# A change to a kernel

A Trainium2 kernel in Tile for eight cores. Each change is traced through the code before it is run; then its result is given, and at the end why.

## The inputs

From the reference program:

~~~python
kernel_name = 'mk_decoder_preln_d1_seqx_r4_babcd8'
~~~

The reference program's inputs, by name, type and shape, before any split over the cores:

~~~text
x: bfloat16 [2, 1024, 256]
ctx_768: bfloat16 [2, 77, 192]
L0_attn_Wq: bfloat16 [256, 256]
L0_attn_Wk: bfloat16 [256, 256]
L0_attn_Wv: bfloat16 [256, 256]
L0_attn_Wo: bfloat16 [256, 256]
L0_attn_pek: bfloat16 [513, 16]
L0_attn_pev: bfloat16 [513, 16]
L0_xattn_Wq: bfloat16 [256, 1024]
L0_xattn_Wk: bfloat16 [192, 1024]
L0_xattn_Wv: bfloat16 [192, 1024]
L0_xattn_Wo: bfloat16 [1024, 256]
L0_xattn_bo: bfloat16 [256]
L0_ffn_wg: bfloat16 [256, 8]
L0_ffn_W: bfloat16 [8, 256, 256]
L0_ffn_b: bfloat16 [8, 256]
~~~

## The kernel

This version passes the check below. Parts that the changes do not touch are left out, as marked.

~~~python
import contextlib
import concourse.bass as bass
import concourse.tile as tile
from concourse import mybir
from concourse.bass import AP
BF = mybir.dt.bfloat16
F32 = mybir.dt.float32
U32 = mybir.dt.uint32
ALU = mybir.AluOpType
ACTF = mybir.ActivationFunctionType
AX = mybir.AxisListType
NEG = -1.0e30
def input_shard_spec():
    return {
        "x": ("core_a", None, None),
        "ctx_768": ("core_a", None, None),
    }
def sap(t, off, dims):
    return AP(t.tensor, t.offset + off, [list(t.ap[0])] + [list(d) for d in dims])
def raw(t):
    return t.tensor if hasattr(t, "tensor") else t
def kernel(tc, ins, outs):
# ... lines 23 to 26 left out
    D = 256
    groups = [list(range(8))]
    with contextlib.ExitStack() as es:
        cst = es.enter_context(tc.tile_pool(name="cst", bufs=1))
        wrk = es.enter_context(tc.tile_pool(name="wrk", bufs=2))
        drm = es.enter_context(tc.tile_pool(name="drm", bufs=1, space=bass.MemoryType.DRAM))
        psA = es.enter_context(tc.tile_pool(name="psA", bufs=1, space=bass.MemoryType.PSUM))
        rot = {"S": 0, "T": 0, "D": 0, "L": 0}
        held = set()
        def turn(k, n):
            v = rot[k]
            while k == "S" and v in held:
                v = (v + 1) % n
            rot[k] = (v + 1) % n
            return v
        def bank(b, dt=F32):
            return psA.tile([128, 512 if dt is F32 else 1024], dt, tag="b%d%s" % (b, "f" if dt is F32 else "h"),
                            name="bk%d" % b, offset=2048 * b)
        def two(s):
            return psA.tile([128, 1024], F32, tag="two%d" % s, name="two%d" % s, offset=4096 * s)
        def ps2():
            return two(turn("S", 3))
        def pair(hold=False):
            s = turn("S", 3)
            if hold:
                held.add(s)
            return bank(2 * s), bank(2 * s + 1)
        def pst():
            return bank(6 + turn("T", 2), BF)
        def pst32():
            return bank(6 + turn("T", 2))
        def pd():
            return two(turn("D", 2))
        spare = [4, 5, 6, 7]
        def pl32():
            return bank(spare[turn("L", len(spare))])
        def plb():
            return bank(spare[turn("L", len(spare))], BF)
        ET = mybir.EngineType
# ... lines 66 to 68 left out
        att_cm = tc.tile_pool(name="att", bufs=1)
# ... lines 70 to 72 left out
        def load(name, shp, src, eng=None):
            t = cst.tile(shp, BF, name=name)
            return t, (eng or nc.sync).dma_start(out=t[:], in_=src)
        pek = ins["L0_attn_pek"]
        pev = ins["L0_attn_pev"]
        x_own = cst.tile([128, 2, D], BF, name="x_own")
        def load_own(a, eng, jj):
            eng.dma_start(out=x_own[:, a, :], in_=AP(raw(x), (jj * 16 + 512 * a) * D, [[64 * D, 8], [D, 16], [1, D]]))
# ... lines 81 to 83 left out
        x_all = cst.tile([128, 8, D], BF, name="x_all")
        xflat = x[0, :, :]
        def load_x(hf):
            nc.sync.dma_start(out=x_all[:, 4 * hf:4 * hf + 4, :],
                              in_=xflat[512 * hf:512 * hf + 512, :].rearrange("(t p) d -> p t d", p=128))
        load_x(0)
        load_x(1)
        PK = drm.tile([400, 16], BF, name="PK")
        nc.sync.dma_start(out=PK[0:63, :], in_=AP(raw(pek), 0, [[0, 63], [1, 16]]))
        nc.sync.dma_start(out=PK[63:391, :], in_=pek[0:328, :])
        wqT = cst.tile([128, 2, D], BF, name="wqT")
        nc.sync.dma_start_transpose(out=wqT[:], in_=ins["L0_attn_Wq"][:, :])
        wkT = cst.tile([128, 2, D], BF, name="wkT")
        nc.sync.dma_start_transpose(out=wkT[:], in_=ins["L0_attn_Wk"][:, :])
        T2 = cst.tile([128, 384], BF, name="T2")
# ... lines 99 to 101 left out
        pev0h, _ = load("pev0h", [128, 1], AP(raw(pev), 0, [[0, 8], [1, 16], [1, 1]]))
        def sel(out, base, pattern, mult, op, fill=0.0):
            nc.gpsimd.affine_select(out=out, in_=out, compare_op=op, fill=fill, base=base, pattern=pattern,
                                    channel_multiplier=mult)
        Qbd = att.tile([128, 2, 16, 16, 8], BF, name="Qbd")
        Qrl = att.tile([128, 2, 2, 16, 8, 8], BF, name="Qrl")
        def mm2(out, lhsT, rhs, start, stop=True):
            for z in range(2):
                nc.tensor.matmul(out=out[64 * z:64 * z + 64], lhsT=lhsT[:, 64 * z:64 * z + 64], rhs=rhs, start=start,
                                 stop=stop, skip_group_check=True)
        def mm1(out, lhsT, rhs, start, stop=True):
            nc.tensor.matmul(out=out, lhsT=lhsT, rhs=rhs, start=start, stop=stop, skip_group_check=True)
        def tr2(out, in_):
            for z in range(2):
                nc.tensor.transpose(out=out[64 * z:64 * z + 64], in_=in_[:, 64 * z:64 * z + 64], identity=ident[:])
        idX = cst.tile([128, 8, 8, 16], BF, name="idX")
        warm = cst.tile([128, 512], BF, name="warm")
        nc.vector.memset(warm[:], 0.0)
        ident = cst.tile([128, 128], BF, name="ident")
# ... lines 121 to 126 left out
        e16 = cst.tile([128, 16], F32, name="e16")
        nc.vector.reduce_sum(out=e16[:], in_=sap(ident, 0, [[1, 16], [16, 8]]), axis=AX.X)
        f8 = cst.tile([128, 8], F32, name="f8")
        nc.vector.reduce_sum(out=f8[:], in_=sap(ident, 0, [[16, 8], [1, 16]]), axis=AX.X)
        bmask = cst.tile([128, 8], BF, name="bmask")
        nc.gpsimd.memset(bmask[:], 1.0)
        mstrip = cst.tile([128, 112], BF, name="mstrip")
# ... lines 134 to 137 left out
        cmask = cst.tile([128, 64], BF, name="cmask")
        nc.gpsimd.tensor_copy(out=cmask[:], in_=mstrip[:, bass.ds(48 - 16 * jj_p, 64)])
        pek0c = cst.tile([128, 1], F32, name="pek0c")
        pek0f = cst.tile([128, 1], F32, name="pek0f")
        nc.gpsimd.tensor_copy(out=pek0f[:], in_=pek0h[:])
        nc.gpsimd.tensor_scalar(out=pek0c[:], in0=pek0f[:], scalar1=0.25, scalar2=None, op0=ALU.mult)
        rm3 = cst.tile([128, 8, 16], F32, name="rm3")
        nc.gpsimd.memset(rm3[:], 1.0)
        sel(rm3[:], 0, [[-1, 8], [-8, 16]], 1, ALU.is_equal)
        rmask = cst.tile([128, 8], F32, name="rmask")
        rowsel = cst.tile([128, 16], BF, name="rowsel")
# ... lines 149 to 151 left out
        zt = cst.tile([128, 16], BF, name="zt")
        nc.gpsimd.memset(zt[:], 0.0)
        DV = drm.tile([512, 16], BF, name="DV")
        nc.gpsimd.dma_start(out=DV[0:128, :], in_=zt[:])
        nc.gpsimd.dma_start(out=DV[384:512, :], in_=zt[:])
        dpev = cst.tile([128, 2, 16], BF, name="dpev")
        Tp = cst.tile([128, 2, 320], BF, name="Tp")
        k2 = cst.tile([128, 8, 154], BF, name="k2")
        woC = cst.tile([128, 4, 256], BF, name="woC")
        eps = cst.tile([128, 1], F32, name="eps")
        nc.vector.memset(eps[:], 1e-5)
        wps = ps2()
        def keep_warm(n):
            for k in range(8 * n):
                nc.tensor.matmul(out=wps[:, 0:64], lhsT=warm[:, 0:128], rhs=warm[:, 0:64], start=True, stop=True)
# ... lines 167 to 169 left out
        NP = 6
        ring = [att.tile([128, 1024], BF, name="P%d" % k) for k in range(NP)]
        Pb = []
        for t, (hh, i) in enumerate(seq):
            n, nb = 64 * (i + 1), (i + 2) // 2
            if T0 <= t < T1 and (hh == 0 or i % 2):
                P = ring[t % NP]
            else:
                P = att.tile([128, nb * 128], BF, name="Q%d" % t)
# ... lines 179 to 181 left out
        def ln_sum(xin, t):
            s6 = wrk.tile([128, 6], F32, tag="bnst", name="bnst", bufs=4)
            nc.vector.bn_stats(out=s6[:], in_=xin[:, t, :])
            return s6
        def ln_var(s6, t, mv):
            nc.vector.bn_aggr(out=mv[:, t, :], in_=s6[:])
        def ln_stat(xin, t, mv):
            ln_var(ln_sum(xin, t), t, mv)
        def ln_rstd(t0, t1, mv, rstd):
            lnv = wrk.tile([128, 8], F32, tag="lnv", name="lnv")
            nc.scalar.activation(out=lnv[:, t0:t1], in_=mv[:, t0:t1, 1], func=ACTF.Ln, bias=eps[:])
            nc.scalar.activation(out=rstd[:, t0:t1], in_=lnv[:, t0:t1], func=ACTF.Exp, scale=-0.5)
        def ln_apply(o, i, mean, rstd):
            nc.vector.tensor_scalar(out=o, in0=i, scalar1=mean, scalar2=rstd, op0=ALU.subtract, op1=ALU.mult)
        def transpose_x(xn, t0, m, xT, ev):
            p = pst()
            for ic in range(2):
                for t in range(m):
                    nc.tensor.transpose(out=p[:, (ic * m + t) * 128:(ic * m + t + 1) * 128],
                                        in_=xn[:, t0 + t, ic * 128:(ic + 1) * 128], identity=ident[:])
            ev(out=xT[:, :, t0 * 128:(t0 + m) * 128],
               in_=p[:, 0:2 * m * 128].rearrange("p (c t) -> p c t", c=2))
        mvo = cst.tile([128, 2, 2], F32, name="mvo")
        rso = cst.tile([128, 2], F32, name="rso")
        xo = cst.tile([128, 2, D], BF, name="xo")
        mva = cst.tile([128, 8, 2], F32, name="mva")
        rsa = cst.tile([128, 8], F32, name="rsa")
        nma = cst.tile([128, 8], F32, name="nma")
        xa = cst.tile([128, 8, D], BF, name="xa")
        xaT = cst.tile([128, 2, 1024], BF, name="xaT")
        xoT = cst.tile([128, 2, 256], BF, name="xoT")
        qT = cst.tile([128, 2, 256], BF, name="qT")
        kT = cst.tile([128, 2, 1024], BF, name="kT")
        def hot(p, n):
            for _ in range(n):
                nc.tensor.matmul(out=p[:, 0:512], lhsT=warm[:, 0:128], rhs=warm[:], start=True, stop=True)
        def transpose_g(t0):
            p = pst()
            for ic in range(2):
                for t in range(2):
                    tr2(p[:, (ic * 2 + t) * 128:(ic * 2 + t + 1) * 128], xa[:, t0 + t, ic * 128:(ic + 1) * 128])
            nc.scalar.copy(out=xaT[:, :, t0 * 128:(t0 + 2) * 128],
                           in_=p[:, 0:512].rearrange("p (c t) -> p c t", c=2))
            yield
        def apply_x(t, act=False):
            if act:
                nc.scalar.activation(out=xa[:, t, :], in_=x_all[:, t, :], func=ACTF.Identity,
                                     bias=nma[:, t:t + 1], scale=rsa[:, t:t + 1])
            else:
                ln_apply(xa[:, t, :], x_all[:, t, :], mva[:, t, 0:1], rsa[:, t:t + 1])
        def negmean_x(t0, t1):
            n = t1 - t0
            nc.vector.scalar_tensor_tensor(out=nma[:, t0:t0 + n], in0=mva[:, t0:t0 + n, 0], scalar=-1.0,
                                           in1=rsa[:, t0:t0 + n], op0=ALU.mult, op1=ALU.mult)
        def keys(hh, k0, k1, heat=0):
            pk = pst32()
            hot(pk, heat)
            for ic in range(2):
                mm2(pk[:, 0:k1 - k0], wkT[:, ic, hh * 128:(hh + 1) * 128], xaT[:, ic, k0:k1], ic == 0, ic == 1)
            yield
            nc.scalar.activation(out=kT[:, hh, k0:k1], in_=pk[:, 0:k1 - k0], func=ACTF.Identity, bias=pek0c[:], scale=0.25)
        def q_block(hh, i0, i1, eng):
            eng.tensor_tensor(out=Qbd[:, hh, i0:i1].rearrange("p i r h -> p (i r) h"),
                              in0=sap(qT, hh * 256 + i0 * 16, [[1, 16 * (i1 - i0)], [0, 8]]),
                              in1=sap(bmask, 0, [[0, 16 * (i1 - i0)], [1, 8]]), op=ALU.mult)
        def q_rel(h0, ps):
            for h in range(h0, h0 + 4):
                mm2(ps[:, (h - h0) * 256:(h - h0 + 1) * 256], idX[:, h].rearrange("p a b -> p (a b)"), qT[:, 0, :], True)
        def q_mask(h0, i0, i1):
            n = i1 - i0
            for rho in range(2):
                nc.vector.tensor_tensor(out=Qrl[:, rho, 0, i0:i1, :, h0:h0 + 4],
                                        in0=sap(qr[h0 // 4], i0 * 16 + rho * 8, [[16, n], [1, 8], [256, 4]]),
                                        in1=sap(bmask, 7, [[0, n], [-1, 8], [0, 4]]), op=ALU.mult)
# ... lines 256 to 289 left out
        nc.scalar.copy(out=qT[:].rearrange("p a b -> p (a b)"), in_=pq[:])
# ... lines 291 to 321 left out
        PT = att.tile([128, 9 * 16, 128], BF, name="PT")
        Ls = [cst.tile([128, 16], F32, name="Ls%d" % hh) for hh in range(2)]
        rsb = cst.tile([128, 16, 4, 16], BF, name="rsb")
        csb = cst.tile([128, 2, 2, 256], BF, name="csb")
        vsb = cst.tile([128, 8 * 256 + 32], BF, name="vsb")
        gbuf = cst.tile([128, 6 * 256 + 32], BF, name="gbuf")
        st = {}
        def pt_at(hh, kb, i):
            return (kb * 16 + i if hh == 0 else (8 - kb) * 16 + 15 - i) * 128
        def half():
            if "half" in st:
                return st.pop("half")
            s = turn("S", 3)
            st["half"] = 2 * s + 1
            return 2 * s
        def scores(t, heat=0):
            hh, i = seq[t]
            n = 64 * (i + 1)
            if n <= 512:
                b = half()
                S = bank(b)
            else:
                b = None
                S = ps2()
# ... lines 346 to 364 left out
        def rowmax(t):
            hh, i = seq[t]
            n = 64 * (i + 1)
            nm = wrk.tile([128, 1], F32, tag="nm", name="nm", bufs=4)
            nc.vector.tensor_reduce(out=nm[:], in_=st[t][:, 0:n], axis=AX.X, op=ALU.max, negate=True)
            st[t] = (st[t], nm)
        def expo(t):
            hh, i = seq[t]
            n = 64 * (i + 1)
            S, nm = st[t]
            P = Pb[t]
            nc.scalar.activation(out=P[:, 0:n], in_=S[:, 0:n], func=ACTF.Exp, bias=nm[:],
                                 accum_out=Ls[hh][:, i:i + 1])
            st[t] = P
        def transp(t):
            hh, i = seq[t]
            nb = (i + 2) // 2
            P = st[t]
            if T0 <= t < T1:
                nc.sync.dma_start_transpose(
                    out=sap(PT, pt_at(hh, 0, i), [[(1 - 2 * hh) * 2048, nb], [1, 128]]), in_=P[:, 0:nb * 128])
                return
            tp = bank(st["bank", t], BF) if t >= 30 else pst()
            for kb in range(nb):
                if t >= 28:
                    nc.tensor.transpose(out=tp[:, kb * 128:(kb + 1) * 128], in_=P[:, kb * 128:(kb + 1) * 128],
                                        identity=ident[:])
                else:
                    tr2(tp[:, kb * 128:(kb + 1) * 128], P[:, kb * 128:(kb + 1) * 128])
            st[t] = tp
        def evac(t):
            hh, i = seq[t]
            nb = (i + 2) // 2
            if T0 <= t < T1:
                return
            tp = st.pop(t)
            nc.vector.tensor_copy(out=sap(PT, pt_at(hh, 0, i), [[(1 - 2 * hh) * 2048, nb], [1, 128]]),
               in_=tp[:, 0:nb * 128].rearrange("p (b q) -> p b q", q=128))
        sg = {}
        def content(hh, CR, g, kbs, first, lo=0, hi=16, base=None):
            base = g * 256 if base is None else base
            for kb in kbs:
                i0 = max(2 * kb, lo)
                for c in range(4):
                    h1 = g * 4 + c
                    h = hh * 8 + h1
                    nc.tensor.matmul(out=CR[32 * c:32 * c + 32, base + 16 * i0:base + 16 * hi],
                                     lhsT=vsb[:, kb * 256 + h * 16:kb * 256 + h * 16 + 32],
                                     rhs=sap(PT, pt_at(hh, kb, i0) + h1, [[(1 - 2 * hh) * 128, hi - i0], [8, 16]]),
                                     start=(first and kb == kbs[0]), stop=True, skip_group_check=True)
# ... lines 415 to 431 left out
        def rt_view(t, o, m):
            return t[:, o:o + 64 * m].rearrange("p (a m s h) -> p a m s h", a=4, m=m, s=2)
        zs = [cst.tile([128, 1024], F32, name="zs%d" % hh) for hh in range(2)]
        rL = [cst.tile([128, 16], F32, name="rL%d" % hh) for hh in range(2)]
        dC = [cst.tile([128, 16, 16], BF, name="dC%d" % hh) for hh in range(2)]
        dR = [cst.tile([128, 16, 8], BF, name="dR%d" % hh) for hh in range(2)]
        def inv_l(hh, lo, hi):
            nc.vector.reciprocal(out=rL[hh][:, lo:hi], in_=Ls[hh][:, lo:hi])
        def diag_l(hh, lo, hi, eng):
            n = hi - lo
            eng.tensor_tensor(out=dC[hh][:, lo:hi, :], in0=sap(rL[hh], lo, [[1, n], [0, 16]]),
                              in1=sap(rowsel, 0, [[0, n], [1, 16]]), op=ALU.mult)
            eng.tensor_tensor(out=dR[hh][:, lo:hi, :], in0=sap(rL[hh], lo, [[1, n], [0, 8]]),
                              in1=sap(rmask, 0, [[0, n], [1, 8]]), op=ALU.mult)
        def norm_c(hh, Z, lo, hi, mm=mm2):
            for g in range(2):
                mm(Z[:, g * 256 + lo * 16:g * 256 + hi * 16],
                    sg["selC"][:, 4 * g:4 * g + 4, :].rearrange("p a b -> p (a b)"),
                    dC[hh][:, lo:hi].rearrange("p a b -> p (a b)"), True)
        def norm_r(hh, Z, lo, hi, mm=mm2):
            for r4 in range(4):
                mm(Z[:, r4 * 128 + lo * 8:r4 * 128 + hi * 8],
                    sg["selR"][:, 4 * r4:4 * r4 + 4, :].rearrange("p a b -> p (a b)"),
                    dR[hh][:, lo:hi].rearrange("p a b -> p (a b)"), True)
        def zcols(t, o, lo, hi):
            return sap(t, o + lo * 16, [[256, 2], [1, (hi - lo) * 16]])
        def zrows(t, o, lo, hi):
            return sap(t, o + lo * 8, [[128, 4], [1, (hi - lo) * 8]])
        def finish_con(hh, C, co, cs, lo, hi):
            nc.vector.tensor_tensor(out=csb[:, hh, :, lo * 16:hi * 16], in0=sap(C, co, [[cs, 2], [1, (hi - lo) * 16]]),
                                    in1=zcols(zs[hh], 0, lo, hi), op=ALU.mult)
        def finish_rel(hh, R, ro, rs, lo, hi, h0=0, h1=8):
            n = hi - lo
            nc.vector.tensor_tensor(out=sap(rsb, hh * 512 + h0 * 64 + lo, [[16, 4], [1, n], [64, h1 - h0]]),
                                    in0=sap(R, ro + h0, [[rs, 4], [8, n], [1, h1 - h0]]),
                                    in1=sap(zs[hh], 512 + lo * 8 + h0, [[128, 4], [8, n], [1, h1 - h0]]), op=ALU.mult)
        def finish_values(hh, C, co, cs, R, ro, rs, lo, hi):
            finish_con(hh, C, co, cs, lo, hi)
            finish_rel(hh, R, ro, rs, lo, hi)
        def values0():
# ... lines 472 to 475 left out
            Z = pst32()
# ... lines 477 to 480 left out
            Z = pst32()
# ... lines 482 to 485 left out
            CC, CR = pst32(), pst32()
# ... lines 487 to 500 left out
        def values_in(k0):
            pv = pst32()
            for kb in range(2):
                for ic in range(2):
                    mm2(pv[:, kb * 256:(kb + 1) * 256], xaT[:, ic, (k0 + kb) * 128:(k0 + kb + 1) * 128],
                        W["wvT"][:, ic, :], ic == 0, ic == 1)
            yield
            (nc.scalar.copy, nc.vector.tensor_copy)[k0 // 2 % 2](out=vsb[:, k0 * 256:(k0 + 2) * 256], in_=pv[:])
        QR1 = wrk.tile([128, 8, 256], BF, tag="QR1", name="QR1", bufs=1)
        def rel_half1(h0):
            ps = pst32()
            for h in range(h0, h0 + 2):
                mm2(ps[:, (h - h0) * 256:(h - h0 + 1) * 256], idX[:, h].rearrange("p a b -> p (a b)"), qT[:, 1, :], True)
            yield
            (nc.scalar.copy, nc.vector.tensor_copy)[h0 // 2 % 2](out=QR1[:, h0:h0 + 2, :].rearrange("p a b -> p (a b)"), in_=ps[:])
        def rel_mask1():
            for i4 in range(12, -1, -4):
                q_block(1, i4, i4 + 4, nc.gpsimd)
                for rho in range(2):
                    nc.gpsimd.tensor_tensor(out=Qrl[:, rho, 1, i4:i4 + 4],
                                            in0=sap(QR1, i4 * 16 + rho * 8, [[16, 4], [1, 8], [256, 8]]),
                                            in1=sap(bmask, 7, [[0, 4], [-1, 8], [0, 8]]), op=ALU.mult)
        W = {}
        wfT = cst.tile([128, 2, 8, 256], BF, name="wfT")
        WD = drm.tile([256, 256], BF, name="WD")
        def late_loads():
            for nm in ("wv", "wo"):
                W[nm + "T"] = cst.tile([128, 2, D], BF, name=nm + "T")
# ... lines 529 to 533 left out
            W["ctx_n"] = cst.tile([77, 192], BF, name="ctx_n")
            nc.sync.dma_start(out=W["ctx_n"][:], in_=ctx[0, :, :])
            for nm in ("L0_xattn_Wk", "L0_xattn_Wv"):
                yield
                t = cst.tile([128, 2, 1024], BF, name=nm)
# ... lines 539 to 541 left out
        def late_loads2():
            W["wq2"], _ = load("wq2", [128, 2, 1024], ins["L0_xattn_Wq"].rearrange("(c p) o -> p c o", p=128))
            W["wg"], _ = load("wg", [128, 2, 8], ins["L0_ffn_wg"].rearrange("(c p) e -> p c e", p=128))
            W["bff"], _ = load("bff", [8, 256], ins["L0_ffn_b"][:, :])
            bo = ins["L0_xattn_bo"]
            W["bo_b"], _ = load("bo_b", [128, 256], AP(raw(bo), 0, [[0, 128], [1, 256]]))
            W["wo2"], _ = load("wo2", [128, 8, 256], ins["L0_xattn_Wo"].rearrange("(c p) f -> p c f", p=128))
        def tables():
            selR = cst.tile([128, 16, 32], BF, name="selR")
            nc.gpsimd.tensor_copy(out=selR[:], in_=sap(rowsel, 0, [[1, 16], [0, 32]]))
            selC = cst.tile([128, 8, 32], BF, name="selC")
            nc.gpsimd.tensor_copy(out=selC[:], in_=sap(rmask, 0, [[1, 8], [0, 32]]))
            sg.update(rowsel=rowsel, selR=selR, selC=selC)
            nc.gpsimd.memset(gbuf[:, 1536:1568], 0.0)
            nc.gpsimd.dma_start(out=gbuf[:, 0:1536].rearrange("p (w e) -> p w e", w=6),
                                in_=AP(DV.tensor, DV.offset + (768 - 256 * jj_p), [[16, 128], [1024, 6], [1, 256]]))
        def wo_tables():
            for c in range(4):
                nc.sync.dma_start(out=woC[32 * c:32 * c + 16, :, :],
                                  in_=AP(WD.tensor, WD.offset + c * 16 * 256, [[256, 16], [64 * 256, 4], [1, 256]]))
                nc.sync.dma_start(out=woR[32 * c:32 * c + 16, :, :],
                                  in_=AP(WD.tensor, WD.offset, [[256, 16], [16 * 256, 16], [1, 256]]))
        def ctx_tables():
            ctx_n = W["ctx_n"]
            tp = pst()
            ctxT = cst.tile([128, 2, 77], BF, name="ctxT")
            W.update(ctxT=ctxT)
            nc.tensor.transpose(out=tp[:, 0:77], in_=ctx_n[:, 0:128], identity=ident[0:77, 0:77])
            nc.tensor.transpose(out=tp[0:64, 128:205], in_=ctx_n[:, 128:192], identity=ident[0:77, 0:77])
            yield
            nc.scalar.copy(out=ctxT[:, 0, :], in_=tp[:, 0:77])
            nc.scalar.copy(out=ctxT[0:64, 1, :], in_=tp[0:64, 128:205])
        def ctx_keys(p0, b=None):
            ctxT, wk2 = W["ctxT"], W["L0_xattn_Wk"]
            pk = pst32() if b is None else bank(b)
            for pr in range(p0, p0 + 2):
                o = (pr - p0) * 128
                mm2(pk[:, o:o + 77], wk2[:, 0, pr * 128:(pr + 1) * 128], ctxT[:, 0, :], True, False)
                mm2(pk[:, o:o + 77], wk2[0:64, 1, pr * 128:(pr + 1) * 128], ctxT[0:64, 1, :], False)
            yield
            pkv = pk[:].rearrange("p (a b) -> p a b", b=128)
            for e in range(2):
                nc.scalar.mul(out=k2[64 * e:64 * e + 64, p0:p0 + 2, 77 * e:77 * e + 77],
                              in_=pkv[64 * e:64 * e + 64, 0:2, 0:77], mul=0.125)
        v2 = cst.tile([77, 16, 65], BF, name="v2")
        nc.gpsimd.memset(v2[:, :, 64:65], 1.0)
        def ctx_values(nn, b=None, ev=nc.scalar.copy):
            ctxT, wv2 = W["ctxT"], W["L0_xattn_Wv"]
            pv = pst32() if b is None else bank(b)
            nc.tensor.matmul(out=pv[0:77, :], lhsT=ctxT[:, 0, :], rhs=wv2[:, 0, nn * 512:(nn + 1) * 512],
                             start=True, stop=False)
            nc.tensor.matmul(out=pv[0:77, :], lhsT=ctxT[0:64, 1, :], rhs=wv2[0:64, 1, nn * 512:(nn + 1) * 512],
                             start=False, stop=True)
            yield
            ev(out=v2[:, nn * 8:nn * 8 + 8, 0:64], in_=pv[0:77, :].rearrange("p (h d) -> p h d", d=64))
        def order_tables():
            myk = cst.tile([128, 8, 16], F32, name="myk")
# ... lines 599 to 601 left out
            kp = cst.tile([128, 1], F32, name="kp")
            kdiv = cst.tile([128, 8], F32, name="kdiv")
            nc.gpsimd.iota(kdiv[:], pattern=[[48, 8]], base=0, channel_multiplier=1,
                           allow_small_or_imprecise_dtypes=True)
            kdm = cst.tile([128, 8], F32, name="kdm")
# ... lines 607 to 611 left out
            ktab = cst.tile([128, 8, 8], F32, name="ktab")
# ... lines 613 to 616 left out
            kk = cst.tile([128, 8], F32, name="kk")
            nc.gpsimd.tensor_copy(out=kk[:], in_=ktab[:].rearrange("p c k -> p (c k)")[:, bass.ds(8 * pid_p, 8)])
            nc.gpsimd.tensor_scalar(out=kk[:], in0=kk[:], scalar1=kp[:], scalar2=None, op0=ALU.add)
            bef = cst.tile([128, 8, 128], BF, name="bef")
# ... lines 621 to 625 left out
            b8 = cst.tile([128, 8], F32, name="b8")
            nc.gpsimd.memset(b8[:], 0.0)
            nc.gpsimd.memset(b8[:, 4:8], 1.0)
            b1 = cst.tile([128, 1], F32, name="b1")
            nc.gpsimd.tensor_copy(out=b1[:], in_=b8[:, bass.ds(pid_p, 1)])
            B1 = cst.tile([128, 128], BF, name="B1")
            nc.gpsimd.tensor_copy(out=B1[:], in_=sap(b1, 0, [[0, 128]]))
            ones = cst.tile([128, 128], BF, name="ones")
            nc.gpsimd.memset(ones[:], 1.0)
            iota8 = cst.tile([128, 8], U32, name="iota8")
# ... lines 636 to 638 left out
            Pm = cst.tile([128, 4, 2, 128], BF, name="Pm")
# ... lines 640 to 647 left out
        def woR_zero():
            nc.gpsimd.memset(woR[:].bitcast(U32), 0)
        woR = cst.tile([128, 16, 256], BF, name="woR")
        CR1 = None
        Z1 = None
        def values1(t):
            nonlocal CR1, Z1
            if t == 28:
                CR1 = pair(True)
            if t == 29:
                inv_l(1, 4, 16)
                diag_l(1, 4, 16, nc.gpsimd)
            if t == 30 or t == 31:
                content(1, CR1[0], t - 30, [2, 3, 4, 5, 6, 7], t == 30)
# ... lines 662 to 681 left out
        def rmasks():
            nc.vector.reduce_sum(out=rmask[:], in_=rm3[:], axis=AX.X)
        def once(f, *a):
            f(*a)
            return iter(())
        def step():
            active[:] = [g for g in active if next(g, "end") != "end"]
        active = [late_loads()]
        step()
# ... lines 691 to 696 left out
        for t in range(33):
# ... lines 698 to 702 left out
                expo(t)
            step()
            if t == 32:
                transp(31)
                Z1 = pair(True)
                inv_l(1, 0, 4)
                diag_l(1, 0, 4, nc.vector)
                norm_c(1, Z1[0], 0, 16, mm1)
                norm_r(1, Z1[1], 0, 16, mm1)
                evac(31)
                nc.scalar.copy(out=zs[1][:, 0:512], in_=Z1[0][:])
                nc.scalar.copy(out=zs[1][:, 512:1024], in_=Z1[1][:])
            elif t == 31:
                transp(30)
                evac(30)
            elif t >= 26:
                transp(t - 2)
                evac(t - 2)
                if t == 30:
                    transp(29)
                    evac(29)
            elif 0 < t < 25:
                transp(t - 1)
                evac(t - 1)
            active += [f() for f in fill.get(t, ())]
            step()
            values1(t)
        while active:
            step()
        acc1 = [pst32(), pst32()]
        def wo_bias(a):
            for ic in range(2):
                nc.tensor.matmul(out=acc1[a][:, 0:256], lhsT=sap(pev0h, 0, [[0, 128]]),
                                 rhs=W["woT"][:, ic, :], start=False, stop=True, skip_group_check=True)
        def wo_con(a):
            for hg in range(4):
                nc.tensor.matmul(out=acc1[a][:, 0:256], lhsT=csb[:, hg // 2, hg % 2, a * 128:(a + 1) * 128],
                                 rhs=woC[:, hg, :], start=(hg == 0), stop=True, skip_group_check=True)
        for g in range(2):
            content(1, CR1[0], g, [0, 1], False)
        for r4 in range(4):
            relat(1, rt_view(CR1[1], 0, 8), r4, 0, 8, r4 == 0)
# ... lines 745 to 749 left out
        def wo_rel():
            for h0 in range(8):
                for h in (h0, h0 + 8):
                    hh = h // 8
                    for c in range(4):
                        nc.tensor.matmul(out=yr[c][64 * hh:64 * hh + 64, 0:256],
                                         lhsT=rsb[32 * c:32 * c + 32, h].rearrange("p a b -> p (a b)"),
                                         rhs=woR[32 * c:32 * c + 32, h, :],
                                         start=(h0 == 0), stop=True, skip_group_check=True)
        wo_con(0)
        wo_bias(0)
        wo_rel()
        wo_con(1)
        ysb = [cst.tile([128, 256], BF, name="ysb%d" % c) for c in range(4)]
        for c in range(4):
            (nc.vector.tensor_copy, nc.scalar.copy)[c % 2](out=ysb[c][:], in_=yr[c][:, 0:256])
        late_g = []
        x1 = cst.tile([128, 2, 256], F32, name="x1")
        mv2 = cst.tile([128, 2, 2], F32, name="mv2")
        rs2 = cst.tile([128, 2], F32, name="rs2")
        xn2 = cst.tile([128, 2, 256], BF, name="xn2")
        xn2T = [cst.tile([128, 2, 128], BF, name="xn2T%d" % a) for a in range(2)]
        for a in range(2):
            if a:
                wo_bias(1)
            for c in range(4):
                nc.tensor.matmul(out=acc1[a][:, 0:256], lhsT=W["Pm"][:, c, a, :],
                                 rhs=ysb[c][:], start=False, stop=True, skip_group_check=True)
        late_g.append(ctx_keys(4, 2))
        next(late_g[-1])
        late_g.append(ctx_keys(6, 3))
        next(late_g[-1])
        late_g.append(ctx_values(1, 1, nc.vector.tensor_copy))
        next(late_g[-1])
        def x1_add(a):
            nc.vector.tensor_tensor(out=x1[:, a, :], in0=x_own[:, a, :], in1=acc1[a][:, 0:256], op=ALU.add)
        x1_add(0)
        b0 = ln_sum(x1, 0)
        ln_var(b0, 0, mv2)
        x1_add(1)
        ln_rstd(0, 1, mv2, rs2)
        next(late_g[0], None)
        b1 = ln_sum(x1, 1)
        ln_apply(xn2[:, 0, :], x1[:, 0, :], mv2[:, 0, 0:1], rs2[:, 0:1])
        ln_var(b1, 1, mv2)
        ln_rstd(1, 2, mv2, rs2)
        pool_order.__exit__(None, None, None)
        att_cm.__exit__(None, None, None)
        late = es.enter_context(tc.tile_pool(name="late", bufs=1, reuse_waits="tile"))
        def ln_T(xn, xnT, a, b, ev):
            p = bank(b, BF)
            for ic in range(2):
                nc.tensor.transpose(out=p[:, ic * 128:(ic + 1) * 128], in_=xn[:, a, ic * 128:(ic + 1) * 128],
                                    identity=ident[:])
            ev(out=xnT[a][:].rearrange("p c t -> p (c t)"), in_=p[:, 0:256])
        q2 = [late.tile([128, 8, 128], BF, name="q2_%d" % a) for a in range(2)]
        def x_q(a, o0, b, ev):
            p = bank(b)
            for oc in range(4):
                for ic in range(2):
                    nc.tensor.matmul(out=p[:, oc * 128:(oc + 1) * 128],
                                     lhsT=W["wq2"][:, ic, (o0 + oc) * 128:(o0 + oc + 1) * 128],
                                     rhs=xn2T[a][:, ic, :], start=(ic == 0), stop=(ic == 1))
            qp[a, o0] = p
            if ev:
                x_qev(a, o0, ev)
        qp = {}
        def x_qev(a, o0, ev):
            ev(out=q2[a][:, o0:o0 + 4, :].rearrange("p a b -> p (a b)"), in_=qp[a, o0][:])
        x1b = late.tile([128, 2, 256], F32, name="x1b")
        nc.gpsimd.tensor_tensor(out=x1b[:], in0=x1[:], in1=sap(W["bo_b"], 0, [[0, 2], [1, 256]]), op=ALU.add)
        nm2 = [[late.tile([128, 128], BF, name="nm2%d%d" % (a, h)) for h in range(2)] for a in range(2)]
        for a in range(2):
            for h in range(2):
                nc.gpsimd.memset(nm2[a][h][:].bitcast(U32), 0)
        nmT = [[late.tile([128, 128], BF, name="nmT%d%d" % (a, h)) for h in range(2)] for a in range(2)]
        p2T = [[late.tile([77, 8, 128], BF, name="p2T%d%d" % (a, h)) for h in range(2)] for a in range(2)]
        a2 = [late.tile([128, 16, 64], BF, name="a2_%d" % a) for a in range(2)]
        a2T = [late.tile([128, 8, 128], BF, name="a2T%d" % a) for a in range(2)]
        rden = late.tile([128, 2, 16], F32, name="rden")
        x2 = late.tile([128, 2, 256], F32, name="x2")
        def x_max(a, half, b2):
            p = two(b2)
            for k in range(4):
                o = (k // 2) * 512 + (k % 2) * 154
                nc.tensor.matmul(out=p[:, o:o + 154], lhsT=q2[a][:, 4 * half + k, :], rhs=k2[:, 4 * half + k, :],
                                 start=True, stop=True)
            nc.vector.tensor_reduce(out=nm2[a][half][:, 0:8].rearrange("p (x y) -> p x y", x=2),
                                    in_=sap(p, 0, [[512, 2], [77, 4], [1, 77]]), axis=AX.X, op=ALU.max, negate=True)
        def x_maxT(a, half, b, ev):
            tp = bank(b, BF)
            nc.tensor.transpose(out=tp[:, 0:128], in_=nm2[a][half][:], identity=ident[:])
            ev(out=nmT[a][half][:], in_=tp[:, 0:128])
        def xcol(h1):
            return (h1 % 2) * 512 + (h1 // 2) * 128
        def x_qk(a, half, b2, heat=0):
            ps = two(b2)
            hot(ps, heat)
            for h1 in range(8):
                h = half * 8 + h1
                e = h % 2
                nc.tensor.matmul(out=ps[0:77, xcol(h1):xcol(h1) + 128],
                                 lhsT=k2[64 * e:64 * e + 64, h // 2, 77 * e:77 * e + 77],
                                 rhs=q2[a][64 * e:64 * e + 64, h // 2, :], start=(h1 < 2), stop=True,
                                 skip_group_check=True)
            return ps
        def x_exp(a, half, ps):
            for h1 in range(8):
                h = half * 8 + h1
                nc.tensor.matmul(out=ps[0:77, xcol(h1):xcol(h1) + 128], lhsT=sap(ident, h1, [[0, 77]]),
                                 rhs=nmT[a][half][:], start=False, stop=True, skip_group_check=True)
            nc.scalar.activation(out=p2T[a][half][:].rearrange("p (h e) q -> p e h q", e=2),
                                 in_=ps[0:77, :].rearrange("p (e h q) -> p e h q", e=2, h=4), func=ACTF.Exp)
        def x_av(a, h0, h1, b, heat=0):
            p = bank(b)
            hot(p, heat)
            for h in range(h0, h1):
                nc.tensor.matmul(out=p[:, (h - h0) * 65:(h - h0 + 1) * 65], lhsT=p2T[a][h // 8][:, h % 8, :],
                                 rhs=v2[:, h, :], start=True, stop=True)
            yield
            n = h1 - h0
            pv = p[:, 0:n * 65].rearrange("p (h d) -> p h d", d=65)
            nc.vector.reciprocal(out=rden[:, a, h0:h1], in_=pv[:, :, 64])
            nc.vector.tensor_tensor(out=a2[a][:, h0:h1, :], in0=pv[:, :, 0:64],
                                    in1=sap(rden, a * 16 + h0, [[1, n], [0, 64]]), op=ALU.mult)
        def x_aT(a, p0, p1, b, ev):
            p = bank(b, BF)
            for pr in range(p0, p1):
                nc.tensor.transpose(out=p[:, (pr - p0) * 128:(pr - p0 + 1) * 128],
                                    in_=a2[a][:, 2 * pr:2 * pr + 2, :].rearrange("p h d -> p (h d)"), identity=ident[:])
            yield
            ev(out=a2T[a][:, p0:p1, :].rearrange("p a b -> p (a b)"), in_=p[:, 0:(p1 - p0) * 128])
        def x_out(a, b, heat=0):
            p = bank(b)
            hot(p, heat)
            for pr in range(8):
                nc.tensor.matmul(out=p[:, 0:256], lhsT=a2T[a][:, pr, :], rhs=W["wo2"][:, pr, :],
                                 start=(pr == 0), stop=(pr == 7))
            yield
            nc.vector.tensor_tensor(out=x2[:, a, :], in0=x1b[:, a, :], in1=p[:, 0:256], op=ALU.add)
        mv3 = cst.tile([128, 2, 2], F32, name="mv3")
        rs3 = cst.tile([128, 2], F32, name="rs3")
        xn3 = cst.tile([128, 2, 256], BF, name="xn3")
        xn3T = [cst.tile([128, 2, 128], BF, name="xn3T%d" % a) for a in range(2)]
        oh = cst.tile([128, 2, 8], BF, name="oh")
        ohf = [cst.tile([128, 8], F32, name="ohf%d" % a) for a in range(2)]
        lg = {}
        gate = cst.tile([128, 2], F32, name="gate")
        mx = [cst.tile([128, 8], F32, name="mx%d" % a) for a in range(2)]
        ix = [cst.tile([128, 8], U32, name="ix%d" % a) for a in range(2)]
        def moe_logits(a, b):
            plg = lg[a] = bank(b)
            for ic in range(2):
                nc.tensor.matmul(out=plg[:, 0:8], lhsT=xn3T[a][:, ic, :], rhs=W["wg"][:, ic, :],
                                 start=(ic == 0), stop=(ic == 1))
        def moe_top(a):
            nc.vector.max(out=mx[a][:], in_=lg[a][:, 0:8])
            nc.vector.max_index(out=ix[a][:], in_max=mx[a][:], in_values=lg[a][:, 0:8])
            for o in (oh[:, a, :], ohf[a][:]):
                nc.vector.tensor_tensor(out=o, in0=W["iota8"][:], in1=sap(ix[a], 0, [[0, 8]]), op=ALU.is_equal)
        def moe_gate(a):
            nmx = wrk.tile([128, 1], F32, tag="nmx", name="nmx")
            ex = wrk.tile([128, 8], F32, tag="ex", name="ex")
            sm = wrk.tile([128, 1], F32, tag="sm", name="sm")
            nc.vector.tensor_scalar(out=nmx[:], in0=mx[a][:, 0:1], scalar1=-1.0, scalar2=None, op0=ALU.mult)
            nc.scalar.activation(out=ex[:], in_=lg[a][:, 0:8], func=ACTF.Exp, bias=nmx[:], accum_out=sm[:])
            nc.vector.reciprocal(out=gate[:, a:a + 1], in_=sm[:])
        ys = [[late.tile([128, 2, 256], BF, name="ys%d%d" % (a, e)) for e in range(4)] for a in range(2)]
        fp = {}
        def moe_ffn(a, e2, b):
            p = fp[a, e2] = bank(b)
            for ic in range(2):
                nc.tensor.matmul(out=p[:], lhsT=xn3T[a][:, ic, :],
                                 rhs=wfT[:, ic, 2 * e2:2 * e2 + 2, :].rearrange("p a b -> p (a b)"),
                                 start=(ic == 0), stop=(ic == 1))
        def moe_take(a, e2, on_act):
            p = fp.pop((a, e2))
            if on_act:
                for e in range(2):
                    nc.scalar.mul(out=ys[a][e2][:, e, :], in_=p[:, e * 256:(e + 1) * 256],
                                  mul=ohf[a][:, 2 * e2 + e:2 * e2 + e + 1])
            else:
                nc.vector.tensor_tensor(out=ys[a][e2][:], in0=p[:].rearrange("p (e f) -> p e f", e=2),
                                        in1=sap(ohf[a], 2 * e2, [[1, 2], [0, 256]]), op=ALU.mult)
        vcopy, acopy = nc.vector.tensor_copy, nc.scalar.copy
        def end(*gs):
            for g in gs:
                next(g, None)
        def begin(g):
            next(g)
            return g
        ln_T(xn2, xn2T, 0, 4, acopy)
        ln_apply(xn2[:, 1, :], x1[:, 1, :], mv2[:, 1, 0:1], rs2[:, 1:2])
        end(late_g[1])
        x_q(0, 0, 6, acopy)
        end(late_g[2])
        ln_T(xn2, xn2T, 1, 5, vcopy)
        x_q(0, 4, 7, acopy)
        x_max(0, 0, 1)
        x_q(1, 0, 4, acopy)
        x_max(0, 1, 0)
        x_q(1, 4, 5, None)
        x_maxT(0, 0, 4, acopy)
        x_qev(1, 4, acopy)
        s00 = x_qk(0, 0, 1)
        x_max(1, 0, 3)
        x_maxT(0, 1, 4, acopy)
        x_exp(0, 0, s00)
        x_max(1, 1, 2)
        s01 = x_qk(0, 1, 0)
        x_exp(0, 1, s01)
        v0 = begin(x_av(0, 0, 6, 2))
        x_maxT(1, 0, 6, vcopy)
        x_maxT(1, 1, 7, vcopy)
        end(v0)
        s10 = x_qk(1, 0, 2)
        x_exp(1, 0, s10)
        v0 = begin(x_av(0, 6, 12, 3))
        s11 = x_qk(1, 1, 3)
        x_exp(1, 1, s11)
        end(v0)
        end(begin(x_av(0, 12, 16, 0)))
        end(begin(x_aT(0, 0, 6, 1, acopy)))
        hot(bank(2), 1)
        v0 = begin(x_av(1, 0, 6, 2))
        t1 = begin(x_aT(0, 6, 8, 3, acopy))
        end(v0)
        end(t1)
        v0 = begin(x_av(1, 6, 12, 4))
        v1 = begin(x_av(1, 12, 16, 5))
        o0 = begin(x_out(0, 0))
        end(v0)
        end(begin(x_aT(1, 0, 3, 6, acopy)))
        end(v1)
        end(begin(x_aT(1, 3, 6, 1, acopy)))
        end(o0)
        t1 = begin(x_aT(1, 6, 8, 7, vcopy))
        b0 = ln_sum(x2, 0)
        end(t1)
        ln_var(b0, 0, mv3)
        o1 = begin(x_out(1, 3))
        ln_rstd(0, 1, mv3, rs3)
        hot(bank(2), 1)
        ln_apply(xn3[:, 0, :], x2[:, 0, :], mv3[:, 0, 0:1], rs3[:, 0:1])
        ln_T(xn3, xn3T, 0, 0, acopy)
        hot(bank(2), 2)
        end(o1)
        b1 = ln_sum(x2, 1)
        moe_logits(0, 1)
        ln_var(b1, 1, mv3)
        moe_ffn(0, 0, 4)
        moe_top(0)
        ln_rstd(1, 2, mv3, rs3)
        moe_ffn(0, 1, 5)
        moe_take(0, 0, True)
        ln_apply(xn3[:, 1, :], x2[:, 1, :], mv3[:, 1, 0:1], rs3[:, 1:2])
        ln_T(xn3, xn3T, 1, 6, vcopy)
        moe_gate(0)
        moe_ffn(0, 2, 0)
        moe_logits(1, 7)
        moe_top(1)
        ohall = cst.tile([128, 8, 16], BF, name="ohall")
# ... lines 1012 to 1016 left out
        gT = cst.tile([8, 2, 128], BF, name="gT")
        accs = [bank(6), bank(7)]
        def moe_sum(a):
            acc = accs[a]
            nc.tensor.matmul(out=acc[:, 0:256], lhsT=gT[:, a, :], rhs=W["bff"][:], start=True, stop=False)
            for e in range(8):
                nc.tensor.matmul(out=acc[:, 0:256], lhsT=ident[:], rhs=ys[a][e // 2][:, e % 2, :], start=False,
                                 stop=(e == 7))
        moe_ffn(0, 3, 2)
        moe_take(0, 1, False)
        moe_take(0, 2, True)
        moe_gate(1)
        moe_take(0, 3, False)
        moe_ffn(1, 0, 3)
        moe_ffn(1, 1, 1)
        moe_take(1, 0, True)
        tp = bank(6, BF)
        for a in range(2):
            nc.tensor.transpose(out=tp[0:8, a * 128:(a + 1) * 128], in_=oh[:, a, :], identity=ident[:])
        nc.scalar.copy(out=gT[:].rearrange("p a b -> p (a b)"), in_=tp[0:8, 0:256])
# ... lines 1037 to 1042 left out
        bef, B1, ones = W["bef"], W["B1"], W["ones"]
# ... lines 1044 to 1055 left out
        lt = cst.tile([128, 2, 8], F32, name="lt")
        ls = cst.tile([128, 2], F32, name="ls")
        keep = cst.tile([128, 2], F32, name="keep")
        ob = [late.tile([128, 256], BF, name="ob%d" % a) for a in range(2)]
# ... lines 1060 to 1067 left out
        every = late.tile([128, 4096], BF, name="every")
# ... lines 1069 to 1082 left out
~~~

## The check

Each version is built for the chip and then run in the instruction-level simulator with its race detector on. The run must end, and the outputs must be finite and agree with the reference within bounds. A version can fail by a data race, a semaphore race, a deadlock, NaN or inf, wrong values, a read of memory that it has not written, or a refusal by the build. The simulator fills memory that was never written with NaN and refuses most reads of bytes that still belong to an earlier tile. Tile gives a tile its slot at its first write; tiles of one tag take their slots in the order in which the code first writes them, while other ready work may be reordered; a deadlock over slots is found when the kernel is built.

## Change 1, to the kernel above

~~~diff
--- before.py
+++ after.py
@@ -191,6 +191,9 @@
             lnv = wrk.tile([128, 8], F32, tag="lnv", name="lnv")
             nc.scalar.activation(out=lnv[:, t0:t1], in_=mv[:, t0:t1, 1], func=ACTF.Ln, bias=eps[:])
             nc.scalar.activation(out=rstd[:, t0:t1], in_=lnv[:, t0:t1], func=ACTF.Exp, scale=-0.5)
+        def ln_rstd_pool(t0, t1, mv, rstd):
+            nc.gpsimd.tensor_scalar(out=rstd[:, t0:t1], in0=mv[:, t0:t1, 1], scalar1=1e-5, scalar2=-0.5, op0=ALU.add,
+                                    op1=ALU.pow)
         def ln_apply(o, i, mean, rstd):
             nc.vector.tensor_scalar(out=o, in0=i, scalar1=mean, scalar2=rstd, op0=ALU.subtract, op1=ALU.mult)
         def transpose_x(xn, t0, m, xT, ev):
@@ -703,18 +706,18 @@
                 expo(t)
             step()
             if t == 32:
-                transp(31)
                 Z1 = pair(True)
-                inv_l(1, 0, 4)
-                diag_l(1, 0, 4, nc.vector)
                 norm_c(1, Z1[0], 0, 16, mm1)
                 norm_r(1, Z1[1], 0, 16, mm1)
-                evac(31)
                 nc.scalar.copy(out=zs[1][:, 0:512], in_=Z1[0][:])
                 nc.scalar.copy(out=zs[1][:, 512:1024], in_=Z1[1][:])
             elif t == 31:
                 transp(30)
                 evac(30)
+                transp(31)
+                inv_l(1, 0, 4)
+                diag_l(1, 0, 4, nc.vector)
+                evac(31)
             elif t >= 26:
                 transp(t - 2)
                 evac(t - 2)
@@ -729,15 +732,19 @@
             values1(t)
         while active:
             step()
-        acc1 = [pst32(), pst32()]
+        acc = bank(7)
+        acc1 = [acc[:, 0:256], acc[:, 256:512]]
+        for a in range(2):
+            nc.tensor.matmul(out=acc1[a], lhsT=ident[:], rhs=x_own[:, a, :], start=(a == 0), stop=True,
+                             skip_group_check=True)
         def wo_bias(a):
             for ic in range(2):
-                nc.tensor.matmul(out=acc1[a][:, 0:256], lhsT=sap(pev0h, 0, [[0, 128]]),
+                nc.tensor.matmul(out=acc1[a], lhsT=sap(pev0h, 0, [[0, 128]]),
                                  rhs=W["woT"][:, ic, :], start=False, stop=True, skip_group_check=True)
         def wo_con(a):
             for hg in range(4):
-                nc.tensor.matmul(out=acc1[a][:, 0:256], lhsT=csb[:, hg // 2, hg % 2, a * 128:(a + 1) * 128],
-                                 rhs=woC[:, hg, :], start=(hg == 0), stop=True, skip_group_check=True)
+                nc.tensor.matmul(out=acc1[a], lhsT=csb[:, hg // 2, hg % 2, a * 128:(a + 1) * 128],
+                                 rhs=woC[:, hg, :], start=False, stop=True, skip_group_check=True)
         for g in range(2):
             content(1, CR1[0], g, [0, 1], False)
         for r4 in range(4):
@@ -764,7 +771,6 @@
         for c in range(4):
             (nc.vector.tensor_copy, nc.scalar.copy)[c % 2](out=ysb[c][:], in_=yr[c][:, 0:256])
         late_g = []
-        x1 = cst.tile([128, 2, 256], F32, name="x1")
         mv2 = cst.tile([128, 2, 2], F32, name="mv2")
         rs2 = cst.tile([128, 2], F32, name="rs2")
         xn2 = cst.tile([128, 2, 256], BF, name="xn2")
@@ -773,7 +779,7 @@
             if a:
                 wo_bias(1)
             for c in range(4):
-                nc.tensor.matmul(out=acc1[a][:, 0:256], lhsT=W["Pm"][:, c, a, :],
+                nc.tensor.matmul(out=acc1[a], lhsT=W["Pm"][:, c, a, :],
                                  rhs=ysb[c][:], start=False, stop=True, skip_group_check=True)
         late_g.append(ctx_keys(4, 2))
         next(late_g[-1])
@@ -781,18 +787,15 @@
         next(late_g[-1])
         late_g.append(ctx_values(1, 1, nc.vector.tensor_copy))
         next(late_g[-1])
-        def x1_add(a):
-            nc.vector.tensor_tensor(out=x1[:, a, :], in0=x_own[:, a, :], in1=acc1[a][:, 0:256], op=ALU.add)
-        x1_add(0)
+        x1 = acc[:].rearrange("p (a d) -> p a d", a=2)
         b0 = ln_sum(x1, 0)
         ln_var(b0, 0, mv2)
-        x1_add(1)
-        ln_rstd(0, 1, mv2, rs2)
+        ln_rstd_pool(0, 1, mv2, rs2)
+        b1 = ln_sum(x1, 1)
+        ln_var(b1, 1, mv2)
+        ln_rstd_pool(1, 2, mv2, rs2)
+        ln_apply(xn2[:, 0, :], x1[:, 0, :], mv2[:, 0, 0:1], rs2[:, 0:1])
         next(late_g[0], None)
-        b1 = ln_sum(x1, 1)
-        ln_apply(xn2[:, 0, :], x1[:, 0, :], mv2[:, 0, 0:1], rs2[:, 0:1])
-        ln_var(b1, 1, mv2)
-        ln_rstd(1, 2, mv2, rs2)
         pool_order.__exit__(None, None, None)
         att_cm.__exit__(None, None, None)
         late = es.enter_context(tc.tile_pool(name="late", bufs=1, reuse_waits="tile"))
@@ -816,8 +819,6 @@
         qp = {}
         def x_qev(a, o0, ev):
             ev(out=q2[a][:, o0:o0 + 4, :].rearrange("p a b -> p (a b)"), in_=qp[a, o0][:])
-        x1b = late.tile([128, 2, 256], F32, name="x1b")
-        nc.gpsimd.tensor_tensor(out=x1b[:], in0=x1[:], in1=sap(W["bo_b"], 0, [[0, 2], [1, 256]]), op=ALU.add)
         nm2 = [[late.tile([128, 128], BF, name="nm2%d%d" % (a, h)) for h in range(2)] for a in range(2)]
         for a in range(2):
             for h in range(2):
@@ -836,8 +837,8 @@
                                  start=True, stop=True)
             nc.vector.tensor_reduce(out=nm2[a][half][:, 0:8].rearrange("p (x y) -> p x y", x=2),
                                     in_=sap(p, 0, [[512, 2], [77, 4], [1, 77]]), axis=AX.X, op=ALU.max, negate=True)
-        def x_maxT(a, half, b, ev):
-            tp = bank(b, BF)
+        def x_maxT(a, half, b, ev, o=0):
+            tp = bank(b, BF)[:, o:]
             nc.tensor.transpose(out=tp[:, 0:128], in_=nm2[a][half][:], identity=ident[:])
             ev(out=nmT[a][half][:], in_=tp[:, 0:128])
         def xcol(h1):
@@ -880,13 +881,13 @@
             yield
             ev(out=a2T[a][:, p0:p1, :].rearrange("p a b -> p (a b)"), in_=p[:, 0:(p1 - p0) * 128])
         def x_out(a, b, heat=0):
-            p = bank(b)
-            hot(p, heat)
+            p = acc1[a]
+            nc.tensor.matmul(out=p, lhsT=W["ones"][0:1, :], rhs=W["bo_b"][0:1, :], start=False, stop=True,
+                             skip_group_check=True)
             for pr in range(8):
-                nc.tensor.matmul(out=p[:, 0:256], lhsT=a2T[a][:, pr, :], rhs=W["wo2"][:, pr, :],
-                                 start=(pr == 0), stop=(pr == 7))
-            yield
-            nc.vector.tensor_tensor(out=x2[:, a, :], in0=x1b[:, a, :], in1=p[:, 0:256], op=ALU.add)
+                nc.tensor.matmul(out=p, lhsT=a2T[a][:, pr, :], rhs=W["wo2"][:, pr, :], start=False, stop=True,
+                                 skip_group_check=True)
+            yield
         mv3 = cst.tile([128, 2, 2], F32, name="mv3")
         rs3 = cst.tile([128, 2], F32, name="rs3")
         xn3 = cst.tile([128, 2, 256], BF, name="xn3")
@@ -944,7 +945,7 @@
         x_q(0, 0, 6, acopy)
         end(late_g[2])
         ln_T(xn2, xn2T, 1, 5, vcopy)
-        x_q(0, 4, 7, acopy)
+        x_q(0, 4, 0, acopy)
         x_max(0, 0, 1)
         x_q(1, 0, 4, acopy)
         x_max(0, 1, 0)
@@ -960,7 +961,7 @@
         x_exp(0, 1, s01)
         v0 = begin(x_av(0, 0, 6, 2))
         x_maxT(1, 0, 6, vcopy)
-        x_maxT(1, 1, 7, vcopy)
+        x_maxT(1, 1, 6, vcopy, 128)
         end(v0)
         s10 = x_qk(1, 0, 2)
         x_exp(1, 0, s10)
@@ -983,26 +984,27 @@
         end(v1)
         end(begin(x_aT(1, 3, 6, 1, acopy)))
         end(o0)
-        t1 = begin(x_aT(1, 6, 8, 7, vcopy))
-        b0 = ln_sum(x2, 0)
+        t1 = begin(x_aT(1, 6, 8, 4, vcopy))
+        b0 = ln_sum(x1, 0)
         end(t1)
         ln_var(b0, 0, mv3)
         o1 = begin(x_out(1, 3))
-        ln_rstd(0, 1, mv3, rs3)
+        ln_rstd_pool(0, 1, mv3, rs3)
         hot(bank(2), 1)
-        ln_apply(xn3[:, 0, :], x2[:, 0, :], mv3[:, 0, 0:1], rs3[:, 0:1])
+        ln_apply(xn3[:, 0, :], x1[:, 0, :], mv3[:, 0, 0:1], rs3[:, 0:1])
         ln_T(xn3, xn3T, 0, 0, acopy)
         hot(bank(2), 2)
         end(o1)
-        b1 = ln_sum(x2, 1)
+        b1 = ln_sum(x1, 1)
+        nc.scalar.copy(out=x2[:].rearrange("p a d -> p (a d)"), in_=acc[:])
         moe_logits(0, 1)
         ln_var(b1, 1, mv3)
         moe_ffn(0, 0, 4)
         moe_top(0)
-        ln_rstd(1, 2, mv3, rs3)
+        ln_rstd_pool(1, 2, mv3, rs3)
         moe_ffn(0, 1, 5)
         moe_take(0, 0, True)
-        ln_apply(xn3[:, 1, :], x2[:, 1, :], mv3[:, 1, 0:1], rs3[:, 1:2])
+        ln_apply(xn3[:, 1, :], x1[:, 1, :], mv3[:, 1, 0:1], rs3[:, 1:2])
         ln_T(xn3, xn3T, 1, 6, vcopy)
         moe_gate(0)
         moe_ffn(0, 2, 0)
~~~

### Trace

1. Hunks in order.
 - `ln_rstd_pool` is new: a GpSimd `tensor_scalar`, add 1e-5 then pow -0.5, on `mv[:, t0:t1, 1]`.
 - In the score loop, `transp(31)`, `inv_l(1, 0, 4)`, `diag_l(1, 0, 4, ...)` and `evac(31)` move from t == 32 to t == 31.
 - `acc1` becomes two halves of one tile, `acc = bank(7)`, tag `b7f`. It is seeded by identity matmuls of `x_own`; `wo_bias`, `wo_con` and the `Pm` matmuls add to it.
 - The SBUF `x1`, `x1_add` and `x1b` go; `x1` is now a view of `acc`.
 - `x_maxT` gets a column offset `o`.
 - `x_out` adds `bo_b` through a one-row matmul and adds `a2T`·`wo2` into `acc1[a]`.
 - Banks: `x_q(0, 4, 7)` goes to bank 0, `x_maxT(1, 1, 7)` to bank 6 at column 128, `x_aT(1, 6, 8, 7)` to bank 4.
 - LN3 reads `x1` and uses `ln_rstd_pool`; `x2` is copied by ScalarE from `acc`.

2. `ln_rstd_pool`: are its operands legal? `mv2`, `mv3`, `rs2`, `rs3` are `cst` tiles in SBUF, so GpSimd touches no PSUM. Variance plus 1e-5 is positive, so the power is finite. Whether GpSimd takes `ALU.pow` the Trainium skill does not say; nothing printed speaks against it. Four calls write columns [0,1) and [1,2), each before its `ln_apply`.

3. Moved loop work. At t = 31 the order is `expo(31)` (the guard is left out, but `expo(t)` stands above the branch), then `transp(30)`, `evac(30)`, `transp(31)`. `transp(31)` reads `st[31]`, which `expo` sets to `P`, and `st["bank", 31]`, which only the left-out part of `scores` can set. `evac(31)` pops the tile. `inv_l(1, 0, 4)` reads `Ls[1]` columns that the expo steps of half 1 write, the last of them step 31 at the latest. At t = 32, `norm_c(1, Z1[0], 0, 16, mm1)` reads `dC[1]` columns 0–3 from the previous trip and 4–15 from t == 29. Data order is kept.

4. Accumulation in bank 7. The first seed matmul has `start=True`. On trn2 that clears the bits over the whole 2 KiB bank in all four quadrants. It writes columns 0–255. The a = 1 seed has `start=False`; its bits are clear, so it overwrites columns 256–511. Every later matmul into `acc1` has `start=False` and adds. `wo_con` with `start=False` therefore adds onto the seed, as wanted. VectorE reads do not change the bits. The group stays right so long as no other `start=True` matmul lands in bank 7.

5. Operands of the new reads. `bn_stats` and `ln_apply` have one PSUM tensor input and SBUF scalars, which VectorE may take. `W["ones"][0:1, :]` is a one-partition stationary of 128 columns against `bo_b[0:1, :]` of 256, output [128, 256]; both bf16. `W["ones"]` is registered in a left-out line of `order_tables`, and a later line reads `W["ones"]` too. The `x2` copy is [128, 512] from one bank, legal on ScalarE.

6. How long does `acc` live? First write: the seed after `while active`. Last accesses: `b1 = ln_sum(x1, 1)`, the `x2` copy, and `ln_apply(xn3[:, 1, :], x1[:, 1, :], ...)`. It spans the whole cross-attention. Which tiles between these points touch byte range 14336–16383 of PSUM? `bank(b)` sits at `2048 * b`; `two(s)` sits at `4096 * s` with 4096 bytes, so `two(0)` is banks 0–1, `two(1)` 2–3, `two(2)` 4–5, `two(3)` 6–7.

7. Walk through the tail with the new numbers: `ln_T` bank 4, `x_q(0,0,6)`, `ln_T` bank 5, `x_q(0,4,0)`, `x_max(0,0,1)` banks 2–3, `x_q(1,0,4)`, `x_max(0,1,0)` banks 0–1, `x_q(1,4,5)`, `x_maxT(0,0,4)`, `x_qk(0,0,1)` banks 2–3, then `x_max(1, 0, 3)`. That last line lies between the edited hunks and is not altered. Its `p = two(b2)` is `two(3)`: bytes 12288–16383, banks 6 and 7. The change moved three explicit users of bank 7 but not this one.

8. Does `x_max` really use the upper half? `o = (k // 2) * 512 + (k % 2) * 154`: for k = 0, 1 columns 0 and 154 (bank 6); for k = 2, 3 columns 512 and 666, bank 7. These are `start=True` matmuls, and the reduce reads from `[512, 2]`. So the tile `two3` needs exactly the bank that `acc` holds.

9. What does the framework do with that? The two tiles have different tags but overlapping addresses in `psA`. A slot is given at the first write, and an earlier tile of the same bytes gives it up only by a release that depends on all its accessors. Two live tiles never share a bank. So the first `x_max(1, 0, 3)` matmul waits for the release of `acc`.

10. Can `acc` be released first? Its accessors include `x_out(1, 3)`, whose matmuls read `a2T[1]`. `a2T[1]` comes from `a2[1]` by `x_aT(1, ...)`; `a2[1]` from `x_av(1, ...)`, which reads `p2T[1][0]`; that from `x_exp(1, 0, s10)`, which reads `nmT[1][0]`; that from `x_maxT(1, 0, 6, vcopy)`, which reads `nm2[1][0]`; and that is the output of the reduce in `x_max(1, 0, 3)`. The circle closes: `two3` waits on `acc`, and `acc` waits on `two3`. No schedule breaks it, because every link from the reduce to `x_out(1, 3)` is a data dependence, and `two3`, written after `acc`, must wait for its release. The removed code had `acc1` finished at `x1_add`, before any of this, and `x_q(0, 4, 7)` evacuated before `two(3)`.

11. If the overlap were instead let through, the k = 2 matmul would clear the bits of bank 7 and overwrite columns 0–307 of `acc`, and later `x1` would read another tile's bytes or wrong sums. That also fails, under another letter, but the release rule comes first.

12. Remaining places. `x_maxT(1, 1, 6, vcopy, 128)` takes a fresh bank 6 tile after the copy of the earlier one; columns 128–255 fit in 1024. `x_aT(1,6,8,4)` follows `x_av(1,6,12,4)`, ended before. `moe_logits(1, 7)` and `accs` take bank 7 only after the last `x1` read. The banks of `yr` are in left-out lines and cannot be judged.

13. Forecast: the one certain fault is `x_max(1, 0, 3)`, whose `two(3)` includes bank 7 while `acc` must live until after `x_out(1)`. The slot wait is circular on every schedule, so the build should find a deadlock. Reading overwritten bytes is the less likely alternative.

Verdict before the run: it deadlocks (chance of passing: 4 in 100).

### Result

The version was refused by the build.

~~~text
AssertionError: tensor_scalar on nc.gpsimd: op0=add and op1=pow must each be one of bypass, add, subtract, mult, max, min, is_equal, is_gt, is_ge, is_le, is_lt, the Pool engine's TENSOR_SCALAR op set (neuron-cc: NCC_IXCG966 "Instruction engine check failed (Pool)"; a bit-vector op pair is a Vector-engine-only form there, NCC_IBIR766). not_equal and the bit-vector ops run on nc.vector.tensor_scalar; divide, pow, mod and abs_max on neither engine's tensor_scalar
~~~

## Trying a fix

The message refuses a GpSimd `tensor_scalar` with op0=add, op1=pow: the Pool set has add but not pow. Only the new `ln_rstd_pool` issues it, through four calls (columns 0 and 1, for mv2 and mv3); step 2 let it pass. The message also bars pow and divide on Vector `tensor_scalar`, so the inverse root needs another route: the printed `ln_rstd`, ScalarE Ln of variance plus 1e-5, then Exp at -0.5. A second fault stands behind it, found in steps 7 to 10: `x_max(1, 0, 3)` needs banks 6 and 7 while `acc` holds bank 7 until after `x_out(1, 3)`. `s11 = x_qk(1, 1, 3)` closes the same circle through `p2T[1][1]`. Both need slots below bank 6: `two(2)` is evacuated at the first, `two(0)` at the second.

~~~diff
--- before.py
+++ after.py
@@ -192,7 +192,4 @@
             nc.scalar.activation(out=lnv[:, t0:t1], in_=mv[:, t0:t1, 1], func=ACTF.Ln, bias=eps[:])
             nc.scalar.activation(out=rstd[:, t0:t1], in_=lnv[:, t0:t1], func=ACTF.Exp, scale=-0.5)
-        def ln_rstd_pool(t0, t1, mv, rstd):
-            nc.gpsimd.tensor_scalar(out=rstd[:, t0:t1], in0=mv[:, t0:t1, 1], scalar1=1e-5, scalar2=-0.5, op0=ALU.add,
-                                    op1=ALU.pow)
         def ln_apply(o, i, mean, rstd):
             nc.vector.tensor_scalar(out=o, in0=i, scalar1=mean, scalar2=rstd, op0=ALU.subtract, op1=ALU.mult)
@@ -791,8 +788,8 @@
         b0 = ln_sum(x1, 0)
         ln_var(b0, 0, mv2)
-        ln_rstd_pool(0, 1, mv2, rs2)
+        ln_rstd(0, 1, mv2, rs2)
         b1 = ln_sum(x1, 1)
         ln_var(b1, 1, mv2)
-        ln_rstd_pool(1, 2, mv2, rs2)
+        ln_rstd(1, 2, mv2, rs2)
         ln_apply(xn2[:, 0, :], x1[:, 0, :], mv2[:, 0, 0:1], rs2[:, 0:1])
         next(late_g[0], None)
@@ -954,5 +951,5 @@
         x_qev(1, 4, acopy)
         s00 = x_qk(0, 0, 1)
-        x_max(1, 0, 3)
+        x_max(1, 0, 2)
         x_maxT(0, 1, 4, acopy)
         x_exp(0, 0, s00)
@@ -967,5 +964,5 @@
         x_exp(1, 0, s10)
         v0 = begin(x_av(0, 6, 12, 3))
-        s11 = x_qk(1, 1, 3)
+        s11 = x_qk(1, 1, 0)
         x_exp(1, 1, s11)
         end(v0)
@@ -990,5 +987,5 @@
         ln_var(b0, 0, mv3)
         o1 = begin(x_out(1, 3))
-        ln_rstd_pool(0, 1, mv3, rs3)
+        ln_rstd(0, 1, mv3, rs3)
         hot(bank(2), 1)
         ln_apply(xn3[:, 0, :], x1[:, 0, :], mv3[:, 0, 0:1], rs3[:, 0:1])
@@ -1002,5 +999,5 @@
         moe_ffn(0, 0, 4)
         moe_top(0)
-        ln_rstd_pool(1, 2, mv3, rs3)
+        ln_rstd(1, 2, mv3, rs3)
         moe_ffn(0, 1, 5)
         moe_take(0, 0, True)
~~~

No pow remains, and `ln_rstd` is already accepted on ScalarE. `x_max(1, 0, 2)` follows the evacuations of banks 4 and 5; `x_qk(1, 1, 0)` follows `x_exp(0, 1, s01)` and precedes the next users of banks 0 and 1. Bank 7 then has no printed user inside the life of `acc`. The risks are left-out lines that name bank 7 or the removed tiles, and the simulator's handling of reads within the long accumulation. Chance of passing: 80 in 100.

The patched version passed the check.

The run confirms that with `ln_rstd` restored and both `two(3)` calls moved the version passes; it was not run on a chip. No run tested the bank moves alone, so the slot deadlock is argued from the code. The refusal is cured. The Pool rstd is given up and returns to ScalarE, and `x_max(1, 0, 2)` now takes the same bytes as `x_max(1, 1, 2)`, so the later call must wait for the earlier one's reduce. No further printed place needs mending.

## Why change 1 failed

The rule is the message's own closed op list for a GpSimd `tensor_scalar`, applied to both ops. Before the change, the inverse root was two ScalarE activations, which that list does not govern.

The rule behind the second fault is that a tile placed on the bytes of a tile written earlier waits for that tile's last use. `acc1` used to end at `x1_add`, ahead of both `two(3)` calls, which kept that wait free of a circle.

On a chip. The build refuses this version, so no program exists and nothing reaches a chip.

The trace in hindsight. Step 2 went wrong. It asked whether the operands of `ln_rstd_pool` are legal and passed `ALU.pow` with "nothing printed speaks against it". The want of a printed prohibition was taken as permission. The printed code offered a hint: its visible GpSimd `tensor_scalar` calls before the change use only `mult` and `add`, and the kernel computed rstd by `Ln` and `Exp` on ScalarE. That was ground for doubt, not proof.

Step 13 then ranked only the bank clash. The circle of steps 6 to 10 holds by the printed code, but the build stopped before slots were assigned, and the patched version lacks the clash, so no run shows its effect. Step 13 also called `x_max(1, 0, 3)` "the one certain fault", while steps 7 and 12 pass over `s11 = x_qk(1, 1, 3)`, which takes the same `two(3)` while `acc` is live. In step 11, the k = 2 matmul would overwrite only columns 0–153 of `acc`; columns 154–307 belong to k = 3.

Slots are assigned after the kernel is traced, whereas the op refused here is met when its instruction is created, so this refusal comes before any slot deadlock.

To carry over. When a change puts an ALU op on an engine's instruction where the printed code never uses it, such as `pow` in a GpSimd `tensor_scalar`, treat its legality as open and ask it before slot faults, because the build can refuse an instruction as it is created, as it did here, and a refusal there would hide them.
